# Gather-slot release moved from a dedicated DVE semaphore onto the `summed` and `mixed` counters, with far windows summed before the main window

A Trainium2 kernel in raw Bass, reviewed for correctness before it was run.

## The reference

~~~python
import numpy as np
import jax
import jax.numpy as jnp
def _softmax(x, axis=-1):
    return jax.nn.softmax(x, axis=axis)
def _gelu(x):
    return jax.nn.gelu(x, approximate=True)
def _silu(x):
    return jax.nn.silu(x)
def _sigmoid(x):
    return jax.nn.sigmoid(x)
def _layernorm(x, axis=-1, eps=1e-05):
    m = jnp.mean(x, axis=axis, keepdims=True)
    v = jnp.var(x, axis=axis, keepdims=True)
    return (x - m) / jnp.sqrt(v + eps)
def _scatter_add(tgt, idx, src, axis=0):
    return tgt.at[idx].add(src)
def _segment_sum(src, seg, n):
    return jax.ops.segment_sum(src, seg, n)
kernel_name = 'mk_gnn_resnorm_d4_gnn_r8_1d918b'
def setup_inputs(seed: int=0):
    np.random.seed(seed)
    _w = jnp.asarray
    def _rec_inputs():
        import jax
        import jax.numpy as jnp
        _gk = jax.random.key(seed)
        x = -0.000202 + 1 * jax.random.normal(jax.random.fold_in(_gk, 1), (12500, 64), jnp.float32)
        src = jax.random.randint(jax.random.fold_in(_gk, 2), (200000,), 0, 12500, jnp.int32)
        dst = jax.random.randint(jax.random.fold_in(_gk, 3), (200000,), 0, 12500, jnp.int32)
        _o = jnp.argsort(dst, stable=True)
        src = src[_o]
        dst = dst[_o]
        edge_attr_32 = 0.000216709 + 1.00012 * jax.random.normal(jax.random.fold_in(_gk, 12), (200000, 32), jnp.float32)
        edge_type_16 = jax.random.randint(jax.random.fold_in(_gk, 14), (200000,), 0, 16, jnp.int32)
        return (x, src, dst, edge_attr_32, edge_type_16)
    x, src, dst, edge_attr_32, edge_type_16 = _rec_inputs()
    def _L0_gnn_setup():
        import jax, jax.numpy as jnp
        import numpy as np
        N_NODES = 12500
        N_EDGES = 200000
        IN_DIM = 64
        HIDDEN = 256
        OUT_DIM = 64
        key = jax.random.key(seed)
        ks = jax.random.split(key, 6)
        x = jax.random.normal(ks[0], (N_NODES, IN_DIM), dtype=jnp.float32)
        edge_index = jax.random.randint(ks[1], (2, N_EDGES), 0, N_NODES, dtype=jnp.int64)
        W1 = jax.random.normal(ks[2], (IN_DIM, HIDDEN), dtype=jnp.float32) / np.sqrt(IN_DIM)
        b1 = jnp.zeros((HIDDEN,), dtype=jnp.float32)
        W2 = jax.random.normal(ks[3], (HIDDEN, OUT_DIM), dtype=jnp.float32) / np.sqrt(HIDDEN)
        b2 = jnp.zeros((OUT_DIM,), dtype=jnp.float32)
        return {'x': x, 'edge_index': edge_index, 'W1': W1, 'b1': b1, 'W2': W2, 'b2': b2}
    _L0_gnn_all = _L0_gnn_setup()
    _L0_gnn_in = {k: v for k, v in _L0_gnn_all.items() if k in ('W1', 'b1', 'W2', 'b2')}
    del _L0_gnn_all
    def _L1_gnn_setup():
        import jax, jax.numpy as jnp
        import numpy as np
        N_NODES = 6250
        N_EDGES = 100000
        D_NODE = 64
        D_EDGE = 32
        D_HID = 128
        def _mlp(x, W1, b1, W2, b2):
            return jax.nn.relu(x @ W1 + b1) @ W2 + b2
        key = jax.random.key(seed)
        ks = jax.random.split(key, 12)
        inp = {'nodes': jax.random.normal(ks[0], (N_NODES, D_NODE), dtype=jnp.float32), 'row': jax.random.randint(ks[1], (N_EDGES,), 0, N_NODES, dtype=jnp.int32), 'col': jax.random.randint(ks[2], (N_EDGES,), 0, N_NODES, dtype=jnp.int32), 'edge_features': jax.random.normal(ks[3], (N_EDGES, D_EDGE), dtype=jnp.float32)}
        d_in_msg = 2 * D_NODE + D_EDGE
        inp['mW1'] = jax.random.normal(ks[4], (d_in_msg, D_HID), dtype=jnp.float32) / np.sqrt(d_in_msg)
        inp['mb1'] = jnp.zeros((D_HID,), dtype=jnp.float32)
        inp['mW2'] = jax.random.normal(ks[5], (D_HID, D_NODE), dtype=jnp.float32) / np.sqrt(D_HID)
        inp['mb2'] = jnp.zeros((D_NODE,), dtype=jnp.float32)
        d_in_upd = 2 * D_NODE
        inp['uW1'] = jax.random.normal(ks[6], (d_in_upd, D_HID), dtype=jnp.float32) / np.sqrt(d_in_upd)
        inp['ub1'] = jnp.zeros((D_HID,), dtype=jnp.float32)
        inp['uW2'] = jax.random.normal(ks[7], (D_HID, D_NODE), dtype=jnp.float32) / np.sqrt(D_HID)
        inp['ub2'] = jnp.zeros((D_NODE,), dtype=jnp.float32)
        return inp
    _L1_gnn_all = _L1_gnn_setup()
    _L1_gnn_in = {k: v for k, v in _L1_gnn_all.items() if k in ('mW1', 'mb1', 'mW2', 'mb2', 'uW1', 'ub1', 'uW2', 'ub2')}
    del _L1_gnn_all
    def _L2_gnn_setup():
        import jax, jax.numpy as jnp
        import numpy as np
        N, E = (12500, 200000)
        D_IN, D_HID, D_OUT = (64, 128, 64)
        BN_EPS = 1e-05
        L2_EPS = 1e-12
        def _xavier(key, shape):
            fan_in, fan_out = (shape[0], shape[1])
            a = np.sqrt(6.0 / (fan_in + fan_out)).astype(np.float32)
            return jax.random.uniform(key, shape, jnp.float32, -a, a)
        def _l2norm(h):
            n = jnp.sqrt(jnp.sum(h * h, axis=-1, keepdims=True))
            return h / jnp.maximum(n, L2_EPS)
        def _sage_mean(h, src, dst, Wl, Wr, b):
            msg = h[src]
            agg = jax.ops.segment_sum(msg, dst, num_segments=N)
            cnt = jax.ops.segment_sum(jnp.ones((src.shape[0], 1), h.dtype), dst, num_segments=N)
            mean = agg / jnp.maximum(cnt, 1.0)
            out = mean @ Wl + b + h @ Wr
            return _l2norm(out)
        key = jax.random.key(seed)
        ks = jax.random.split(key, 8)
        x = jax.random.normal(ks[0], (N, D_IN), jnp.float32)
        edge_index = jax.random.randint(ks[1], (2, E), 0, N)
        return dict(x=x, edge_index=edge_index, Wl1=_xavier(ks[2], (D_IN, D_HID)), Wr1=_xavier(ks[3], (D_IN, D_HID)), b1=jnp.zeros((D_HID,), jnp.float32), gamma1=jnp.ones((D_HID,), jnp.float32), beta1=jnp.zeros((D_HID,), jnp.float32), Wl2=_xavier(ks[4], (D_HID, D_OUT)), Wr2=_xavier(ks[5], (D_HID, D_OUT)), b2=jnp.zeros((D_OUT,), jnp.float32))
    _L2_gnn_all = _L2_gnn_setup()
    _L2_gnn_in = {k: v for k, v in _L2_gnn_all.items() if k in ('Wl1', 'Wr1', 'b1', 'gamma1', 'beta1', 'Wl2', 'Wr2', 'b2')}
    del _L2_gnn_all
    def _L3_gnn_setup():
        import jax, jax.numpy as jnp
        import numpy as np
        N_NODES = 6250
        N_EDGES = 100000
        D_IN = 64
        D_OUT = 64
        NUM_RELS = 16
        key = jax.random.key(seed)
        k1, k2, k3, k4, k5 = jax.random.split(key, 5)
        feat = jax.random.normal(k1, (N_NODES, D_IN), dtype=jnp.float32)
        weight = jax.random.normal(k2, (NUM_RELS, D_IN, D_OUT), dtype=jnp.float32) * 0.05
        src = jax.random.randint(k3, (N_EDGES,), 0, N_NODES, dtype=jnp.int32)
        dst = jax.random.randint(k4, (N_EDGES,), 0, N_NODES, dtype=jnp.int32)
        etypes = jax.random.randint(k5, (N_EDGES,), 0, NUM_RELS, dtype=jnp.int32)
        return {'feat': feat, 'weight': weight, 'src': src, 'dst': dst, 'etypes': etypes}
    _L3_gnn_all = _L3_gnn_setup()
    _L3_gnn_in = {k: v for k, v in _L3_gnn_all.items() if k in ('weight',)}
    del _L3_gnn_all
    return {'x': x, 'src': src, 'dst': dst, 'edge_attr_32': edge_attr_32, 'edge_type_16': edge_type_16, 'L0_gnn_W1': _L0_gnn_in['W1'], 'L0_gnn_b1': _L0_gnn_in['b1'], 'L0_gnn_W2': _L0_gnn_in['W2'], 'L0_gnn_b2': _L0_gnn_in['b2'], 'L1_gnn_mW1': _L1_gnn_in['mW1'], 'L1_gnn_mb1': _L1_gnn_in['mb1'], 'L1_gnn_mW2': _L1_gnn_in['mW2'], 'L1_gnn_mb2': _L1_gnn_in['mb2'], 'L1_gnn_uW1': _L1_gnn_in['uW1'], 'L1_gnn_ub1': _L1_gnn_in['ub1'], 'L1_gnn_uW2': _L1_gnn_in['uW2'], 'L1_gnn_ub2': _L1_gnn_in['ub2'], 'L2_gnn_Wl1': _L2_gnn_in['Wl1'], 'L2_gnn_Wr1': _L2_gnn_in['Wr1'], 'L2_gnn_b1': _L2_gnn_in['b1'], 'L2_gnn_gamma1': _L2_gnn_in['gamma1'], 'L2_gnn_beta1': _L2_gnn_in['beta1'], 'L2_gnn_Wl2': _L2_gnn_in['Wl2'], 'L2_gnn_Wr2': _L2_gnn_in['Wr2'], 'L2_gnn_b2': _L2_gnn_in['b2'], 'L3_gnn_weight': _L3_gnn_in['weight']}
def reference(x, src, dst, edge_attr_32, edge_type_16, L0_gnn_W1, L0_gnn_b1, L0_gnn_W2, L0_gnn_b2, L1_gnn_mW1, L1_gnn_mb1, L1_gnn_mW2, L1_gnn_mb2, L1_gnn_uW1, L1_gnn_ub1, L1_gnn_uW2, L1_gnn_ub2, L2_gnn_Wl1, L2_gnn_Wr1, L2_gnn_b1, L2_gnn_gamma1, L2_gnn_beta1, L2_gnn_Wl2, L2_gnn_Wr2, L2_gnn_b2, L3_gnn_weight):
    import jax
    import jax.numpy as jnp
    def _L0_gnn_ref(x, edge_index, W1, b1, W2, b2):
        import jax, jax.numpy as jnp
        import numpy as np
        N_NODES = 12500
        N_EDGES = 200000
        IN_DIM = 64
        HIDDEN = 256
        OUT_DIM = 64
        src, dst = (edge_index[0], edge_index[1])
        aggr = jax.ops.segment_sum(x[src], dst, num_segments=N_NODES)
        h = x + aggr
        h = jax.nn.elu(h @ W1 + b1)
        return h @ W2 + b2
    def _L1_gnn_ref(nodes, row, col, edge_features, mW1, mb1, mW2, mb2, uW1, ub1, uW2, ub2):
        import jax, jax.numpy as jnp
        import numpy as np
        N_NODES = 6250
        N_EDGES = 100000
        D_NODE = 64
        D_EDGE = 32
        D_HID = 128
        def _mlp(x, W1, b1, W2, b2):
            return jax.nn.relu(x @ W1 + b1) @ W2 + b2
        msg_in = jnp.concatenate([nodes[row], nodes[col], edge_features], axis=-1)
        messages = _mlp(msg_in, mW1, mb1, mW2, mb2)
        aggregated = jax.ops.segment_sum(messages, col, num_segments=nodes.shape[0])
        upd_in = jnp.concatenate([nodes, aggregated], axis=-1)
        return _mlp(upd_in, uW1, ub1, uW2, ub2)
    def _L2_gnn_ref(x, edge_index, Wl1, Wr1, b1, gamma1, beta1, Wl2, Wr2, b2):
        import jax, jax.numpy as jnp
        import numpy as np
        N, E = (12500, 200000)
        D_IN, D_HID, D_OUT = (64, 128, 64)
        BN_EPS = 1e-05
        L2_EPS = 1e-12
        def _xavier(key, shape):
            fan_in, fan_out = (shape[0], shape[1])
            a = np.sqrt(6.0 / (fan_in + fan_out)).astype(np.float32)
            return jax.random.uniform(key, shape, jnp.float32, -a, a)
        def _l2norm(h):
            n = jnp.sqrt(jnp.sum(h * h, axis=-1, keepdims=True))
            return h / jnp.maximum(n, L2_EPS)
        def _sage_mean(h, src, dst, Wl, Wr, b):
            msg = h[src]
            agg = jax.ops.segment_sum(msg, dst, num_segments=N)
            cnt = jax.ops.segment_sum(jnp.ones((src.shape[0], 1), h.dtype), dst, num_segments=N)
            mean = agg / jnp.maximum(cnt, 1.0)
            out = mean @ Wl + b + h @ Wr
            return _l2norm(out)
        src, dst = (edge_index[0], edge_index[1])
        h = _sage_mean(x, src, dst, Wl1, Wr1, b1)
        mu = jnp.mean(h, axis=0)
        var = jnp.mean((h - mu) ** 2, axis=0)
        h = gamma1 * (h - mu) * jax.lax.rsqrt(var + BN_EPS) + beta1
        h = jax.nn.relu(h)
        out = _sage_mean(h, src, dst, Wl2, Wr2, b2)
        out = out + x
        return _l2norm(out)
    def _L3_gnn_ref(feat, weight, src, dst, etypes):
        import jax, jax.numpy as jnp
        import numpy as np
        N_NODES = 6250
        N_EDGES = 100000
        D_IN = 64
        D_OUT = 64
        NUM_RELS = 16
        num_rels = weight.shape[0]
        h_src = feat[src]
        msg = jnp.zeros((h_src.shape[0], weight.shape[2]), dtype=feat.dtype)
        for r in range(num_rels):
            mask = etypes == r
            msg = msg + h_src * mask[:, None].astype(feat.dtype) @ weight[r]
        out = jax.ops.segment_sum(msg, dst, num_segments=feat.shape[0])
        return out
    edge_index = jnp.stack([src, dst])
    x = _layernorm(x + _L0_gnn_ref(x, edge_index, L0_gnn_W1, L0_gnn_b1, L0_gnn_W2, L0_gnn_b2), axis=-1)
    x = _layernorm(x + _L1_gnn_ref(x, src, dst, edge_attr_32, L1_gnn_mW1, L1_gnn_mb1, L1_gnn_mW2, L1_gnn_mb2, L1_gnn_uW1, L1_gnn_ub1, L1_gnn_uW2, L1_gnn_ub2), axis=-1)
    x = _layernorm(x + _L2_gnn_ref(x, edge_index, L2_gnn_Wl1, L2_gnn_Wr1, L2_gnn_b1, L2_gnn_gamma1, L2_gnn_beta1, L2_gnn_Wl2, L2_gnn_Wr2, L2_gnn_b2), axis=-1)
    x = _layernorm(x + _L3_gnn_ref(x, L3_gnn_weight, src, dst, edge_type_16), axis=-1)
    return x
_drawn_inputs = setup_inputs
def setup_inputs(seed=0):
    import zlib
    import numpy as np
    out = dict(_drawn_inputs(seed))
    spreads = {'L0_gnn_b1': (0.0, 0.362),
     'L0_gnn_b2': (0.0, 0.314),
     'L1_gnn_mb1': (0.0, 0.1),
     'L1_gnn_mb2': (0.0, 0.1),
     'L1_gnn_ub1': (0.0, 0.562),
     'L1_gnn_ub2': (0.0, 0.316),
     'L2_gnn_b1': (0.0, 0.8),
     'L2_gnn_gamma1': (1.0, 0.6),
     'L2_gnn_beta1': (0.0, 0.8),
     'L2_gnn_b2': (0.0, 0.8)}
    factors = {'L2_gnn_Wl1': 8.0, 'L2_gnn_Wr1': 7.363, 'L2_gnn_Wl2': 7.964, 'L2_gnn_Wr2': 5.671}
    for name, (base, spread) in spreads.items():
        noise = np.random.default_rng([zlib.crc32(name.encode()), seed]).standard_normal(out[name].shape)
        drawn = base * np.exp(spread * noise) if base else spread * noise
        out[name] = jnp.asarray(drawn.astype(out[name].dtype))
    for name, factor in factors.items():
        out[name] = (out[name] * factor).astype(out[name].dtype)
    return out
~~~

## The kernel before

This version passed the check below.

Parts that the change does not touch are left out, as marked.

~~~python
from contextlib import ExitStack
import concourse.bass as bass
from concourse import mybir
from concourse.alu_op_type import AluOpType as ALU
F32 = mybir.dt.float32
I32 = mybir.dt.int32
I16 = mybir.dt.int16
ACT = mybir.ActivationFunctionType
AX = mybir.AxisListType
N = 12500
E = 200000
D = 64
H = 128
DE = 32
R = 16
P = 128
GROUP = 8
SUPER = GROUP * P
SLOTS = 4
SUPERS = -(-E // (SUPER * SLOTS)) * SLOTS
TURNS = SUPERS // SLOTS
CHUNKS = SUPERS * GROUP
UNIT = 250
HALF = UNIT // 2
UNITS = N // UNIT
WIN = P - DE
NPAD = N + P + 44
LAYERS = 5
LN_EPS = 1e-5
BN_EPS = 1e-5
NORM_FLOOR_SQ = 1e-24
RMAX = bass.bass_isa.ReduceOp.max
SPANS_READY, ROWS_READY, PREP_READY, TABLES_READY = 5, 31, 33, 35
ROWS_OUT = 4 * 16
CHAIN = [6, 4, 4, 12, 4]
def gnn_kernel(nc, x, xT, src_c, dst_c, dst_r, type_c, efT, W1, b1, W2, b2, mW1, mb1, mW2T, mb2,
               uW1, ub1, uW2, ub2, Wl1, Wr1, sb1, gamma, beta, Wl2, Wr2, sb2, Wrel, out):
    ctx = ExitStack()
    with ctx:
        def sb(name, shape, dt=F32):
            return ctx.enter_context(nc.sbuf_tensor(name, shape, dt))
        def sem(name):
            return ctx.enter_context(nc.semaphore(name))
        def dram(name, shape, dt=F32):
            return nc.dram_tensor(name, shape, dt, kind="Internal").ap()
# ... lines 46 to 48 left out
        h_tab = dram("h_tab", [N, H])
        rel_tab = dram("rel_tab", [N * R, D])
        dst_rows = dram("dst_rows", [1, (SUPERS + 2) * SUPER], I16)
        X = sb("X", [P, 2 * UNITS, D + 1])
        AGG = sb("AGG", [P, NPAD])
        HT = sb("HT", [P, N])
        INV = sb("INV", [P, 2 * UNITS])
        SRC = sb("SRC", [P, CHUNKS + SLOTS * GROUP], I32)
        IDX3 = sb("IDX3", [P, CHUNKS + SLOTS * GROUP], I32)
        DREL = sb("DREL", [P, SUPERS + 1, GROUP])
        FIRST = sb("FIRST", [P, SUPERS + 2])
        FIRSTP = sb("FIRSTP", [P, SUPERS + 2])
        FIRST_I = sb("FIRST_I", [1, SUPERS + 2], I32)
        WINS_I = sb("WINS_I", [1, SUPERS + 2], I32)
        DONE_I = sb("DONE_I", [1, TURNS + 1], I32)
        IDXB = sb("IDXB", [P, SLOTS, GROUP], I32)
        G = sb("G", [P, SLOTS, GROUP, P])
        OH = sb("OH", [P, 2, GROUP, WIN])
        DCUR = sb("DCUR", [P, GROUP])
        FCUR = sb("FCUR", [P, 1])
        TICK = sb("TICK", [1, SLOTS])
        MIXT = HT[:, 0:2 * SUPER].rearrange("p (b e) -> p b e", b=2)
        o = 2 * SUPER
        MIXW = HT[:, o:o + 2 * H].rearrange("p (b n) -> p b n", b=2)
        o += 2 * H
        MOREW = HT[0:WIN, o:o + H]
        o += H
        HID = HT[:, o:o + 2 * SUPER].rearrange("p (b e) -> p b e", b=2)
        o += 2 * SUPER
        DROW = HT[0:WIN, o:o + SUPER].bitcast(I16).rearrange("p (b e) -> p b e", b=2)
        o += SUPER
        DI = HT[:, o:o + CHUNKS].bitcast(I32)
        o += CHUNKS
        DF = HT[:, o:o + CHUNKS]
        o += CHUNKS
        T1 = HT[:, o:o + CHUNKS].bitcast(I32)
        o += CHUNKS
        DST16 = HT[:, o:o + CHUNKS // 2].bitcast(I16)
        FA = sb("FA", [1, 2, SUPERS])
        IOTA = sb("IOTA", [P, P])
        PIOTA = sb("PIOTA", [P, 1])
        IDENT = sb("IDENT", [P, P])
        ONES = sb("ONES", [P, HALF])
        ZERO = sb("ZERO", [P, UNIT])
# ... lines 93 to 114 left out
        Z = sb("Z", [P, UNIT])
        XU = sb("XU", [P, 2, D + 1])
        IU = sb("IU", [P, 2])
        XT = sb("XT", [D + 1, UNIT])
        POS = sb("POS", [P, 2 * UNIT])
        NEG = sb("NEG", [P, 2 * UNIT])
        HB = POS[:, 0:UNIT]
        Y = sb("Y", [P, 2, H])
        Y2 = sb("Y2", [P, 2, H])
        XS = sb("XS", [P, 2, D])
        ST6 = sb("ST6", [P, 2, 6])
        MV = sb("MV", [P, 2, 2])
        SS = sb("SS", [P, 2])
        VE = sb("VE", [P, 2])
        SQ = sb("SQ", [P, 2])
        RS = sb("RS", [P, 2])
        STG = sb("STG", [P, 2, R * D])
        GH = STG[:, 0, 0:2 * H].rearrange("p (a c) -> p a c", a=2)
        MM = STG[:, 0, 0:2 * SUPERS]
        MR = STG[:, 1, 0:2 * SUPERS]
        BST = sb("BST", [P, UNITS, 6])
        BMV = sb("BMV", [P, 2])
        BT = sb("BT", [P, 4])
        BSC = sb("BSC", [P, 1])
        BSH = sb("BSH", [P, 1])
        BC = sb("BC", [P, 3])
        CROW = sb("CROW", [P, H])
        GROW = sb("GROW", [P, H])
        def pb(name, shape):
            return ctx.enter_context(nc.psum_tensor(name, shape, F32))
        PH = [pb("PH0", [P, SUPER]), pb("PH1", [P, SUPER])]
        PAG = [pb("PAG0", [P, 512]), pb("PAG1", [P, 512])]
        NA = pb("NA", [P, 512])
        NB = pb("NB", [P, 512])
        PT = NB[:, 256:256 + UNIT]
        x_in = sem("x_in")
        src_in = sem("src_in")
        rows_in = sem("rows_in")
        x_loaded = sem("x_loaded")
        loaded = sem("loaded")
        agg_zero = sem("agg_zero")
        zero_ready = sem("zero_ready")
        const_pool = sem("const_pool")
        prep = sem("prep")
        spans_out = sem("spans_out")
        rows_out = sem("rows_out")
        products = sem("products")
        idx_staged = [sem(f"idx_staged{h}") for h in range(SLOTS)]
        gathered = [sem(f"gathered{h}") for h in range(SLOTS)]
        released = sem("released")
        onehot_ready = sem("onehot_ready")
        summed = sem("summed")
        added = sem("added")
        pool_go, act_go, dve_go = sem("pool_go"), sem("act_go"), sem("dve_go")
        pe_go, sp_go = sem("pe_go"), sem("sp_go")
        far_hot = sem("far_hot")
        far_summed = sem("far_summed")
        far_step = sem("far_step")
        ef_in = [sem("ef_in0"), sem("ef_in1")]
        hotT_ready = sem("hotT_ready")
        pre_done = sem("pre_done")
        mixed = sem("mixed")
        relu_done = sem("relu_done")
        more_in = sem("more_in")
        more_hot = sem("more_hot")
        more_done = sem("more_done")
        staged = [sem(f"staged{p}") for p in range(LAYERS)]
        cleared = [sem(f"cleared{p}") for p in range(LAYERS)]
        chain = [sem(f"chain{p}") for p in range(LAYERS)]
        y_ready = [sem(f"y_ready{p}") for p in range(LAYERS)]
# ... lines 185 to 214 left out
        ALL_LOADED = 16 * (len(early) + 1)
        block = ctx.enter_context(nc.Block())
        def rows_of(tab, u):
            return tab[bass.ds(u * UNIT, UNIT), :].rearrange("(a p) c -> p a c", p=HALF)
        def within(at):
            return nc.s_assert_within(at, 0, N)
        def units_of_turn(eng, i):
            return [eng.value_load(DONE_I[0:1, bass.ds(i + k, 1)], min_val=0, max_val=UNITS) for k in range(2)]
        def stage_of_turn(eng, turn_units, node, h):
            lo, hi = turn_units
            with eng.If(hi > lo):
                node(nc.s_assert_within(lo, 0, UNITS - 1), h)
                if h == SLOTS - 1:
                    second = eng.snap(lo + 1)
                    with eng.If(hi > second):
                        units(eng, second, hi, node)
# ... lines 231 to 234 left out
        def first_left(eng):
            return eng.value_load(DONE_I[0:1, TURNS:TURNS + 1], min_val=0, max_val=UNITS)
        STORE = [32, 16, 16, 32, 16]
        def all_stored(p):
# ... lines 239 to 242 left out
        def _(sp):
# ... lines 244 to 258 left out
            def stream(s, b):
                w0 = sp.value_load(FIRST_I[0:1, bass.ds(s, 1)], min_val=0, max_val=N)
                sp.dma_start(MIXT[WIN:P, b, :], efT[:, bass.ds(s * SUPER, SUPER)]).then_inc(ef_in[b], 16)
                sp.dma_start(DROW[:, b, :], dst_rows[:, bass.ds(s * SUPER, SUPER)].to_broadcast([WIN, SUPER]))\
                  .then_inc(ef_in[b], 16)
                sp.dma_start(MIXW[0:WIN, b, :], near_tab[bass.ds(w0, WIN), :]).then_inc(ef_in[b], 16)
                n = sp.value_load(WINS_I[0:1, bass.ds(s, 1)], min_val=1, max_val=P + 4)
                with sp.If(n > 1):
                    with sp.Fori(1, n) as it:
                        sp.reg_add(more, more, 1)
                        sp.wait_ge(more_done, sp.snap(more))
                        sp.dma_start(MOREW, near_tab[bass.ds(within(w0 + it * WIN), WIN), :])\
                          .then_inc(more_in, 16)
                    sp.wait_ge(more_done, sp.snap(sp.snap(more) + 1))
                    sp.sem_inc(sp_go, 1)
            more = sp.alloc_register("sp_more")
            sp.reg_mov(more, 0)
            sp.wait_ge(const_pool, 2)
            sp.wait_ge(src_in, 16)
            for p in range(LAYERS):
                numbers = IDX3 if p == 4 else SRC
                if p == 4:
                    sp.wait_ge(prep, TABLES_READY)
                for h in range(SLOTS if p else 0):
                    sp.wait_ge(gathered[h], 16 * GROUP * TURNS * p)
                    sp.wait_ge(idx_staged[h], 16 * (TURNS + 1) * p)
# ... lines 285 to 291 left out
                with sp.Fori(0, TURNS) as i:
                    for h in range(SLOTS):
                        sp.wait_ge(gathered[h], slot_gathered(p, i))
                        sp.sem_inc(sp_go, 1)
                        sp.dma_start(IDXB[:, h, :], numbers[:, bass.ds(i * (SLOTS * GROUP) + (SLOTS + h) * GROUP, GROUP)])\
                          .then_inc(idx_staged[h], 16)
                        if p == 1:
                            sp.wait_ge(pre_done, i * SLOTS + (h + 2))
                            sp.sem_inc(sp_go, 1)
                            stream(i * SLOTS + (h + 2), h % 2)
            for h in range(SLOTS):
                sp.wait_ge(idx_staged[h], 16 * (TURNS + 1) * LAYERS)
            sp.wait_ge(stored[4], all_stored(4))
        @block.gpsimd
        def _(pool):
            nc.gpsimd.memset(SRC[:, CHUNKS:], 0).then_inc(const_pool, 1)
            nc.gpsimd.memset(IDX3[:, CHUNKS:], 0).then_inc(const_pool, 1)
            nc.gpsimd.iota(IOTA[:, :], [[1, P]], base=0, channel_multiplier=0,
                           allow_small_or_imprecise_dtypes=True).then_inc(const_pool, 1)
            nc.gpsimd.iota(PIOTA[:, :], [[0, 1]], base=0, channel_multiplier=1,
                           allow_small_or_imprecise_dtypes=True).then_inc(const_pool, 1)
            def gathers(p, i, h):
                pool.wait_ge(idx_staged[h], i * 16 + 16 * ((TURNS + 1) * p + 1))
                pool.wait_ge(released, i * SLOTS + (SUPERS * p + h + 1))
                pool.sem_inc(pool_go, 1)
                for j in range(GROUP):
                    pool.indirect_dma_start(
                        out=G[:, h, j, 0:tabs[p].shape[1]], out_offset=None, in_=tabs[p],
                        in_offset=bass.IndirectOffsetOnAxis(ap=IDXB[:, h, j:j + 1], axis=0),
                    ).then_inc(gathered[h], 16)
            tabs = [x, far_tab, x2_tab, h_tab, rel_tab]
            for p in range(LAYERS):
                if p == 1:
                    pool.wait_ge(stored[0], all_stored(0))
                if p == 2:
                    pool.wait_ge(stored[1], all_stored(1))
                if p == 3:
                    pool.wait_ge(stored[2], all_stored(2))
                if p == 4:
                    pool.wait_ge(stored[3], all_stored(3))
                start = 0
                if p == 0:
                    for h in range(SLOTS):
                        gathers(0, 0, h)
                        if h == 0:
                            pool.wait_ge(prep, SPANS_READY)
                            nc.gpsimd.partition_all_reduce(MR, MM, P, RMAX).then_inc(spans_out, 1)
                    start = 1
                with pool.Fori(start, TURNS) as i:
                    for h in range(SLOTS):
                        gathers(p, i, h)
        @block.scalar
        def _(act):
# ... lines 345 to 347 left out
            def flip_copy(p, u):
                m = D + 1 if p == 1 else D
                act.wait_ge(flipped[p], u + 1)
                nc.scalar.activation(XT[0:m, :], PT[0:m, :], ACT.Copy).then_inc(flip_copied[p], 1)
            def tile_free(p, u):
                act.wait_ge(stored[p], u * STORE[p] + STORE[p])
                act.sem_inc(act_go, 1)
            def node0(u, stage):
                if stage == 1:
# ... lines 357 to 384 left out
            def node2(u, stage):
# ... lines 386 to 394 left out
                if stage == 3:
                    act.wait_ge(h_ready, u + 1)
                    act.dma_start(rows_of(h_tab, u), GH[0:HALF, :, :]).then_inc(stored[2], 16)
                    act.wait_ge(l2_flipped, u + 1)
                    act.sem_inc(act_go, 1)
                    nc.scalar.activation(HT[:, bass.ds(u * UNIT, UNIT)], NA[:, 0:UNIT], ACT.Copy).then_inc(l2_kept, 1)
            def node3(u, stage):
                if stage == 0:
                    nc.scalar.activation(HB, HT[:, bass.ds(u * UNIT, UNIT)], ACT.Relu,
                                         bias=BSH[:, 0:1], scale=BSC[:, 0:1]).then_inc(l3_hot, 1)
                if stage == 1:
# ... lines 406 to 414 left out
                if stage == 3:
                    flip_copy(3, u)
                    tile_free(3, u)
                    for a in range(2):
# ... lines 419 to 423 left out
                        act.wait_ge(l3_map_copied, u * 4 + (2 * a + 2))
                        act.dma_start(rel_tab[bass.ds(u * (UNIT * R) + a * (HALF * R), HALF * R), :]
                                      .rearrange("(p r) d -> p (r d)", r=R), STG[0:HALF, a, :]).then_inc(stored[3], 16)
            def node4(u, stage):
# ... lines 428 to 436 left out
            for p in range(LAYERS):
                act.sem_inc(stored[p], STORE[p])
            act.wait_ge(zero_ready, 1)
            nc.scalar.copy(AGG[D:P, 0:N].rearrange("p (u n) -> p u n", n=UNIT),
# ... lines 441 to 444 left out
            act.wait_ge(prep, TABLES_READY)
            act.sem_inc(act_go, 1)
            for p in range(LAYERS):
                if p == 2:
# ... lines 449 to 452 left out
                with act.Fori(0, TURNS) as i:
                    turn_units = units_of_turn(act, i)
                    for h in range(SLOTS):
                        if p == 1:
                            act.wait_ge(mixed, i * SLOTS + (h + 2))
                            nc.scalar.activation(HID[:, h % 2, :], HID[:, h % 2, :], ACT.Relu).then_inc(relu_done, 1)
                        if p == 3:
                            act.wait_ge(bn_shifted, i * SLOTS + (h + 1))
                            nc.scalar.activation(G[:, h, :, :], G[:, h, :, :], ACT.Relu).then_inc(bn_relu, 1)
                        stage_of_turn(act, turn_units, node[p], h)
                left = first_left(act)
                units(act, left, UNITS, node[p])
                if p == 2:
                    batch_norm_root()
        @block.vector
        def _(dve):
            step = [0]
            def link(ins):
                step[0] += 1
                ins.then_inc(prep, 1)
                dve.wait_ge(prep, step[0])
            nc.vector.memset(ONES[:, :], 1.0)
            nc.vector.memset(rows[:, 3 * D:3 * D + H], 0.0)
            nc.vector.memset(G[:, :, :, D:D + 1], 1.0).then_inc(released, SLOTS)
            nc.vector.memset(ZERO[:, :], 0.0).then_inc(zero_ready, 1)
            dve.wait_ge(x_in, 16)
            link(nc.vector.tensor_copy(DF, DI))
            DFv = DF.rearrange("p (s j) -> p s j", j=GROUP)
            link(nc.vector.tensor_reduce(MM[:, 0:SUPERS], DFv, AX.X, ALU.max))
            link(nc.vector.tensor_reduce(MR[:, 0:SUPERS], DFv, AX.X, ALU.min))
            link(nc.vector.tensor_scalar_mul(MM[:, SUPERS:], MR[:, 0:SUPERS], -1.0))
            link(nc.vector.memset(FIRST[:, SUPERS:], 0.0))
            assert step[0] == SPANS_READY
            dve.wait_ge(const_pool, 4)
            link(nc.vector.tensor_scalar(IDENT[:, :], IOTA[:, :], PIOTA[:, 0:1], None, ALU.is_equal))
            dve.wait_ge(spans_out, 1)
            link(nc.vector.memset(WINS_I[:, SUPERS:], 1))
            link(nc.vector.tensor_scalar_mul(FIRST[:, 0:SUPERS], MR[:, SUPERS:], -1.0))
            link(nc.vector.tensor_scalar(FIRSTP[:, :], FIRST[:, :], PIOTA[:, 0:1], None, ALU.add))
            link(nc.vector.tensor_copy(FIRST_I[:, :], FIRST[0:1, :]))
            link(nc.vector.tensor_tensor(DREL[:, 0:SUPERS, :], DFv,
                                         FIRST[:, 0:SUPERS].unsqueeze(2).to_broadcast([P, SUPERS, GROUP]),
                                         ALU.subtract))
            link(nc.vector.tensor_copy(DREL[:, SUPERS, :], DREL[:, 0, :]))
            assert WIN == 3 * 32 and N // 32 < 512
            link(nc.vector.tensor_tensor(FA[:, 0, 0:SUPERS], MR[0:1, 0:SUPERS], FIRST[0:1, 0:SUPERS], ALU.subtract))
            wins = WINS_I[:, 0:SUPERS]
            link(nc.vector.tensor_copy(wins, FA[:, 0, 0:SUPERS]))
            link(nc.vector.tensor_single_scalar(wins, wins, 5, ALU.logical_shift_right))
            link(nc.vector.tensor_scalar(wins, wins, 171.0, None, ALU.mult))
            link(nc.vector.tensor_single_scalar(wins, wins, 9, ALU.logical_shift_right))
            link(nc.vector.tensor_scalar(wins, wins, 1.0, None, ALU.add))
            link(nc.vector.memset(FA[:, :, :], float(N)))
            link(nc.vector.tensor_reduce(FA[:, 0, 0:TURNS], FIRST[0:1, 0:SUPERS].rearrange("p (i h) -> p i h", h=SLOTS),
                                         AX.X, ALU.min))
            a = 0
            for k in (1, 2, 4, 8, 16, 32):
                link(nc.vector.tensor_tensor(FA[:, 1 - a, 0:TURNS], FA[:, a, 0:TURNS], FA[:, a, k:k + TURNS], ALU.min))
                a = 1 - a
            link(nc.vector.tensor_scalar(FA[:, 1 - a, 0:TURNS], FA[:, a, 0:TURNS], -(UNIT - 1) / 2, 1.0 / UNIT,
                                         ALU.add, ALU.mult))
            link(nc.vector.tensor_scalar_max(FA[:, a, 0:TURNS], FA[:, 1 - a, 0:TURNS], 0.0))
            link(nc.vector.tensor_copy(DONE_I[:, 1:], FA[:, a, 0:TURNS]))
            link(nc.vector.memset(DONE_I[:, 0:2], 0))
            dve.wait_ge(rows_in, 16)
            link(nc.vector.tensor_copy(DST16, T1))
            assert step[0] == ROWS_READY, step[0]
            dve.wait_ge(products, 1)
            link(nc.vector.tensor_copy(mu[:, :], NA[:, 0:H]))
            link(nc.vector.tensor_copy(u1[D:D + 1, :], NB[0:1, 0:H]))
            dve.wait_ge(agg_zero, 2)
            dve.sem_inc(mixed, 1)
            dve.sem_inc(added, 2)
            assert step[0] == PREP_READY, step[0]
            def one_hot(b, d):
                return nc.vector.tensor_tensor(OH[:, b, :, :], IOTA[:, 0:WIN].unsqueeze(1).to_broadcast([P, GROUP, WIN]),
                                               d.unsqueeze(2).to_broadcast([P, GROUP, WIN]), ALU.is_equal)
            def targets(s):
                return DREL[:, bass.ds(s, 1), :].rearrange("p a j -> p (a j)")
            one_hot(0, targets(0)).then_inc(onehot_ready, 1)
            dve.wait_ge(src_in, 16)
            dve.wait_ge(loaded, ALL_LOADED)
            link(nc.vector.tensor_scalar(DI, SRC[:, 0:CHUNKS], float(R), None, ALU.mult))
            link(nc.vector.tensor_tensor(IDX3[:, 0:CHUNKS], IDX3[:, 0:CHUNKS], DI, ALU.add))
            assert step[0] == TABLES_READY, step[0]
            far = dve.alloc_register("dve_far")
            steps = dve.alloc_register("dve_steps")
            more = dve.alloc_register("dve_more")
            for reg in (far, steps, more):
                dve.reg_mov(reg, 0)
            def far_link(ins):
                ins.then_inc(far_step, 1)
                dve.reg_add(steps, steps, 1)
                dve.wait_ge(far_step, dve.snap(steps))
                dve.sem_inc(dve_go, 1)
            def add_window(b, m, at):
                dst = AGG[0:m, bass.ds(at, WIN)]
                return nc.vector.tensor_tensor(dst, dst, PAG[b][0:m, 0:WIN], ALU.add)
            def add_super(p, s, h, m):
                b = h % 2
                w0 = dve.value_load(FIRST_I[0:1, bass.ds(s, 1)], min_val=0, max_val=N)
                n = dve.value_load(WINS_I[0:1, bass.ds(s, 1)], min_val=1, max_val=P + 4)
                dve.wait_ge(summed, s + (SUPERS * p + 1))
                dve.wait_ge(added, s + (SUPERS * p + 2))
                add_window(b, m, w0).then_inc(added, 1)
                with dve.If(n > 1):
                    dve.wait_ge(added, s + (SUPERS * p + 3))
                    far_link(nc.vector.tensor_scalar(DCUR[:, :], targets(s), 0.0, None, ALU.add))
                    with dve.Fori(1, n) as it:
                        far_link(nc.vector.tensor_scalar(DCUR[:, :], DCUR[:, :], -float(WIN), None, ALU.add))
                        one_hot(b, DCUR[:, :]).then_inc(far_hot, 1)
                        dve.reg_add(far, far, 1)
                        dve.wait_ge(far_summed, dve.snap(far))
                        far_link(add_window(b, m, within(w0 + it * WIN)))
                if p != 1:
                    release(h)
            def release(h):
                nc.vector.memset(TICK[:, h:h + 1], 0.0).then_inc(released, 1)
            def hot_T(t, b, uses, first=False):
                dve.wait_ge(ef_in[b], uses * 48)
                if not first:
                    dve.wait_ge(pre_done, t)
                dve.sem_inc(dve_go, 1)
                nc.vector.tensor_scalar(MIXT[0:WIN, b, :], DROW[:, b, :], FIRSTP[0:WIN, bass.ds(t, 1)], None,
                                        ALU.is_equal).then_inc(hotT_ready, 1)
            def more_hot_T(t, b):
                n = dve.value_load(WINS_I[0:1, bass.ds(t, 1)], min_val=1, max_val=P + 4)
                with dve.If(n > 1):
                    dve.wait_ge(pre_done, t + 2)
                    far_link(nc.vector.tensor_scalar(FCUR[:, :], FIRSTP[:, bass.ds(t, 1)], 0.0, None, ALU.add))
                    with dve.Fori(1, n) as it:
                        dve.reg_add(more, more, 1)
                        dve.wait_ge(more_done, dve.snap(more))
                        far_link(nc.vector.tensor_scalar(FCUR[:, :], FCUR[:, :], float(WIN), None, ALU.add))
                        nc.vector.tensor_scalar(MIXT[0:WIN, b, :], DROW[:, b, :], FCUR[0:WIN, 0:1], None,
                                                ALU.is_equal).then_inc(more_hot, 1)
                    dve.wait_ge(more_done, dve.snap(dve.snap(more) + 1))
                    dve.sem_inc(dve_go, 1)
            def move(dst, src_):
                return nc.vector.tensor_scalar(dst, src_, 1.0, None, ALU.mult)
# ... lines 593 to 601 left out
            def fetch(p, u, m):
                move(Z[0:m, :], AGG[0:m, bass.ds(u * UNIT, UNIT)])
                if p in (2, 3):
                    move(IU[0:HALF, :], INV[0:HALF, bass.ds(u * 2, 2)])
                last = move(XU[0:HALF, :, :] if p else XU[0:HALF, :, 0:D],
                            X[0:HALF, bass.ds(u * 2, 2), :] if p else X[0:HALF, bass.ds(u * 2, 2), 0:D])
                last.then_inc(staged[p], 1)
                dve.wait_ge(staged[p], u + 1)
                nc.vector.tensor_scalar(AGG[:, bass.ds(u * UNIT, UNIT)], ZERO[:, :], 0.0, None, ALU.add)\
                  .then_inc(cleared[p], 1)
            def layer_norm(p, u, run, n=1, k=0):
                run(nc.vector.bn_stats(ST6[0:HALF, 0, :], Y[0:HALF, 0, 0:D]),
                    nc.vector.bn_stats(ST6[0:HALF, 1, :], Y[0:HALF, 1, 0:D]))
                dve.sem_inc(dve_go, 1)
                run(nc.vector.bn_aggr(MV[0:HALF, 0, :], ST6[0:HALF, 0, :]),
                    nc.vector.bn_aggr(MV[0:HALF, 1, :], ST6[0:HALF, 1, :]))
# ... lines 618 to 626 left out
                if p < 4:
                    dve.wait_ge(x_new[p], u + 1)
                    move(X[0:HALF, bass.ds(u * 2, 2), 0:D], XS[0:HALF, :, :]).then_inc(x_kept[p], 1)
            def inverse_norm(p, u, run, w, n, k):
                y = Y[0:HALF, :, 0:w]
# ... lines 632 to 639 left out
            def node0(u, stage):
# ... lines 641 to 643 left out
                if stage == 1:
# ... lines 645 to 651 left out
                    degree = NB[0:HALF, 508:510]
                    move(X[0:HALF, bass.ds(u * 2, 2), D], degree)
                    run(nc.vector.tensor_scalar(IU[0:HALF, :], degree, 1.0, None, ALU.max))
                    run(nc.vector.reciprocal(SS[0:HALF, :], IU[0:HALF, :]))
                    move(INV[0:HALF, bass.ds(u * 2, 2)], SS[0:HALF, :])
                    dve.wait_ge(l0_pos, u + 1)
                    dve.wait_ge(l0_exp, u + 1)
# ... lines 659 to 677 left out
            def node2(u, stage):
# ... lines 679 to 696 left out
                if stage == 3:
                    dve.wait_ge(l2_kept, u + 1)
                    dve.sem_inc(dve_go, 1)
                    nc.vector.bn_stats(BST[:, bass.ds(u, 1), :].rearrange("p a c -> p (a c)"), NA[:, 0:UNIT])\
                      .then_inc(l2_stats, 1)
            def batch_norm():
# ... lines 703 to 726 left out
            def node3(u, stage):
# ... lines 728 to 733 left out
                if stage == 1:
# ... lines 735 to 738 left out
                    add_normed(run, 0)
                    dve.sem_inc(dve_go, 1)
                if stage == 2:
                    run, done = steps_of(3, u, 5)
# ... lines 743 to 756 left out
            for p in range(LAYERS):
                m = (D + 1, H, D, H, D)[p]
                if p:
                    dve.wait_ge(cleared[p - 1], UNITS)
                    if p != 3:
                        dve.wait_ge(x_kept[p - 1], UNITS)
                    dve.sem_inc(dve_go, 1)
                if p == 1:
                    hot_T(0, 0, 1, first=True)
                    more_hot_T(0, 0)
                with dve.Fori(0, TURNS) as i:
                    turn_units = units_of_turn(dve, i)
                    for h in range(SLOTS):
                        if p == 1:
                            hot_T(i * SLOTS + (h + 1), (h + 1) % 2, i * (SLOTS // 2) + ((h + 1) // 2 + 1))
                            dve.wait_ge(pre_done, i * SLOTS + (h + 2))
                            dve.wait_ge(gathered[h], slot_gathered(p, i))
                            nc.vector.tensor_tensor(HID[:, h % 2, :], PH[h % 2][:, :],
                                                    G[:, h, :, :].rearrange("p j c -> p (j c)"), ALU.add)\
                              .then_inc(mixed, 1)
                            release(h)
                        if p == 3:
                            shift(p, i, h)
                        if h:
                            add_super(p, i * SLOTS + (h - 1), h - 1, m)
                        else:
                            with dve.If(i > 0):
                                add_super(p, nc.s_assert_within(i * SLOTS - 1, 0, SUPERS - 1), SLOTS - 1, m)
                        one_hot((h + 1) % 2, targets(i * SLOTS + (h + 1))).then_inc(onehot_ready, 1)
                        if p == 1:
                            more_hot_T(i * SLOTS + (h + 1), (h + 1) % 2)
                        if h == 0:
                            dve.wait_ge(added, i * SLOTS + (SUPERS * p + 2))
                            dve.sem_inc(dve_go, 1)
                        stage_of_turn(dve, turn_units, node[p], h)
                left = first_left(dve)
                add_super(p, SUPERS - 1, SLOTS - 1, m)
                dve.wait_ge(added, SUPERS * (p + 1) + 2)
                units(dve, left, UNITS, node[p])
                if p == 2:
                    batch_norm()
        @block.tensor
        def _(pe):
            def mm(dst, lhsT, rhs, start=True, stop=True):
                return nc.tensor.matmul(dst, lhsT, rhs, start=start, stop=stop, skip_group_check=True)
            def with_bias(dst, lhsT, rhs, bias):
                mm(dst, lhsT, rhs, stop=False)
                return mm(dst, ONES[0:1, 0:HALF], bias, start=False)
            def half(a):
                return slice(a * HALF, (a + 1) * HALF)
            pe.sem_inc(more_done, 1)
            pe.sem_inc(pre_done, 1)
            pe.wait_ge(loaded, ALL_LOADED)
            mm(NA[:, 0:H], mw2T[:, :], uw1b[:, :])
            mm(NB[0:1, 0:H], mb2c[:, :], uw1b[:, :]).then_inc(products, 1)
            pe.wait_ge(prep, PREP_READY)
            pe.sem_inc(pe_go, 1)
            far = pe.alloc_register("pe_far")
            more = pe.alloc_register("pe_more")
            for reg in (far, more):
                pe.reg_mov(reg, 0)
            def sum_window(p, h, m):
                msg = HID[:, h % 2, :].rearrange("p (j c) -> p j c", j=GROUP) if p == 1 else G[:, h, :, :]
                for j in range(GROUP):
                    last = mm(PAG[h % 2][0:m, 0:WIN], msg[:, j, 0:m], OH[:, h % 2, j, :], j == 0, j == GROUP - 1)
                return last
            def sum_super(p, i, h, n, m):
                pe.wait_ge(onehot_ready, i * SLOTS + (SUPERS * p + h + 1))
                pe.wait_ge(added, i * SLOTS + (SUPERS * p + h + 1))
                if p == 1:
                    pe.wait_ge(relu_done, i * SLOTS + (h + 1))
                elif p == 3:
                    pe.wait_ge(bn_relu, i * SLOTS + (h + 1))
                else:
                    pe.wait_ge(gathered[h], i * (16 * GROUP) + 16 * GROUP * (TURNS * p + 1))
                sum_window(p, h, m).then_inc(summed, 1)
                with pe.If(n > 1):
                    with pe.Fori(1, n) as it:
                        pe.reg_add(far, far, 1)
                        pe.wait_ge(far_hot, pe.snap(far))
                        sum_window(p, h, m).then_inc(far_summed, 1)
            def pre(t, b, uses, first=False):
                n = pe.value_load(WINS_I[0:1, bass.ds(t, 1)], min_val=1, max_val=P + 4)
                pe.wait_ge(ef_in[b], uses * 48)
                pe.wait_ge(hotT_ready, t + 1)
                if not first:
                    pe.wait_ge(mixed, t)
                pe.sem_inc(pe_go, 1)
                for j in range(GROUP):
                    c = slice(j * P, (j + 1) * P)
                    last = mm(PH[b][:, c], MIXT[:, b, c], MIXW[:, b, :], j % 4 == 0, j % 4 == 3)
                last.then_inc(pre_done, 1)
                with pe.If(n > 1):
                    with pe.Fori(1, n) as it:
                        pe.reg_add(more, more, 1)
                        window = pe.snap(more)
                        landed = pe.snap(window * 16)
                        pe.wait_ge(more_in, landed)
                        pe.wait_ge(more_hot, window)
                        for j in range(GROUP):
                            c = slice(j * P, (j + 1) * P)
                            last = mm(PH[b][:, c], MIXT[0:WIN, b, c], MOREW, False, j % 4 == 3)
# ... lines 859 to 863 left out
            def node0(u, stage):
# ... lines 865 to 878 left out
                if stage == 3:
# ... lines 880 to 885 left out
                    pe.wait_ge(l0_maps_copied, u + 1)
                    pe.sem_inc(pe_go, 1)
            def node1(u, stage):
                if stage == 1:
# ... lines 890 to 940 left out
            for p in range(LAYERS):
# ... lines 942 to 944 left out
                with pe.Fori(0, TURNS) as i:
                    turn_units = units_of_turn(pe, i)
                    for h in range(SLOTS):
                        n = pe.value_load(WINS_I[0:1, bass.ds(i * SLOTS + h, 1)], min_val=1, max_val=P + 4)
                        if p == 1:
                            pre(i * SLOTS + (h + 1), (h + 1) % 2, i * (SLOTS // 2) + ((h + 1) // 2 + 1))
# ... lines 951 to 956 left out
def kernel(x, src, dst, edge_attr_32, edge_type_16, L0_gnn_W1, L0_gnn_b1, L0_gnn_W2, L0_gnn_b2,
# ... lines 958 to 987 left out
    args = [nc.dram_tensor(f"in_{name}", a.shape, mybir.dt.from_np(a.dtype), kind="ExternalInput").ap()
            for name, a in arrays.items()]
    out = nc.dram_tensor("out", (N, D), F32, kind="ExternalOutput").ap()
# ... lines 991 to 994 left out
~~~

## The change

The change removes the `released` semaphore and the small `TICK` memsets that existed only to raise it. The Pool engine now learns that a gather slot is free from counters that already exist: `mixed` in layer 1, where the DVE is the last reader of `G`, and `summed` in the other layers. To make `summed` mean that the last read of the slot is over, the extra windows of a wide super are summed first, the one-hot is rebuilt, and the main window is summed last. The start values of `summed` and `mixed` become `SLOTS`, so the first four gathers pass.

~~~diff
--- before.py
+++ after.py
@@ -65,9 +65,8 @@
         G = sb("G", [P, SLOTS, GROUP, P])
         OH = sb("OH", [P, 2, GROUP, WIN])
         DCUR = sb("DCUR", [P, GROUP])
         FCUR = sb("FCUR", [P, 1])
-        TICK = sb("TICK", [1, SLOTS])
         MIXT = HT[:, 0:2 * SUPER].rearrange("p (b e) -> p b e", b=2)
         o = 2 * SUPER
         MIXW = HT[:, o:o + 2 * H].rearrange("p (b n) -> p b n", b=2)
         o += 2 * H
@@ -160,9 +159,8 @@
         rows_out = sem("rows_out")
         products = sem("products")
         idx_staged = [sem(f"idx_staged{h}") for h in range(SLOTS)]
         gathered = [sem(f"gathered{h}") for h in range(SLOTS)]
-        released = sem("released")
         onehot_ready = sem("onehot_ready")
         summed = sem("summed")
         added = sem("added")
         pool_go, act_go, dve_go = sem("pool_go"), sem("act_go"), sem("dve_go")
@@ -311,9 +309,14 @@
             nc.gpsimd.iota(PIOTA[:, :], [[0, 1]], base=0, channel_multiplier=1,
                            allow_small_or_imprecise_dtypes=True).then_inc(const_pool, 1)
             def gathers(p, i, h):
                 pool.wait_ge(idx_staged[h], i * 16 + 16 * ((TURNS + 1) * p + 1))
-                pool.wait_ge(released, i * SLOTS + (SUPERS * p + h + 1))
+                if p == 1:
+                    pool.wait_ge(mixed, i * SLOTS + (h + 1))
+                elif p == 2:
+                    pool.wait_ge(summed, i * SLOTS + (SUPERS * 2 + h + 1))
+                else:
+                    pool.wait_ge(summed, i * SLOTS + (SUPERS * p + h + 1))
                 pool.sem_inc(pool_go, 1)
                 for j in range(GROUP):
                     pool.indirect_dma_start(
                         out=G[:, h, j, 0:tabs[p].shape[1]], out_offset=None, in_=tabs[p],
@@ -472,9 +475,9 @@
                 ins.then_inc(prep, 1)
                 dve.wait_ge(prep, step[0])
             nc.vector.memset(ONES[:, :], 1.0)
             nc.vector.memset(rows[:, 3 * D:3 * D + H], 0.0)
-            nc.vector.memset(G[:, :, :, D:D + 1], 1.0).then_inc(released, SLOTS)
+            nc.vector.memset(G[:, :, :, D:D + 1], 1.0).then_inc(summed, SLOTS)
             nc.vector.memset(ZERO[:, :], 0.0).then_inc(zero_ready, 1)
             dve.wait_ge(x_in, 16)
             link(nc.vector.tensor_copy(DF, DI))
             DFv = DF.rearrange("p (s j) -> p s j", j=GROUP)
@@ -520,9 +523,9 @@
             dve.wait_ge(products, 1)
             link(nc.vector.tensor_copy(mu[:, :], NA[:, 0:H]))
             link(nc.vector.tensor_copy(u1[D:D + 1, :], NB[0:1, 0:H]))
             dve.wait_ge(agg_zero, 2)
-            dve.sem_inc(mixed, 1)
+            dve.sem_inc(mixed, SLOTS)
             dve.sem_inc(added, 2)
             assert step[0] == PREP_READY, step[0]
             def one_hot(b, d):
                 return nc.vector.tensor_tensor(OH[:, b, :, :], IOTA[:, 0:WIN].unsqueeze(1).to_broadcast([P, GROUP, WIN]),
@@ -551,24 +554,25 @@
             def add_super(p, s, h, m):
                 b = h % 2
                 w0 = dve.value_load(FIRST_I[0:1, bass.ds(s, 1)], min_val=0, max_val=N)
                 n = dve.value_load(WINS_I[0:1, bass.ds(s, 1)], min_val=1, max_val=P + 4)
-                dve.wait_ge(summed, s + (SUPERS * p + 1))
+                dve.wait_ge(summed, s + (SUPERS * p + SLOTS + 1))
                 dve.wait_ge(added, s + (SUPERS * p + 2))
                 add_window(b, m, w0).then_inc(added, 1)
+            def far_super(p, s, h, m):
+                b = h % 2
+                n = dve.value_load(WINS_I[0:1, bass.ds(s, 1)], min_val=1, max_val=P + 4)
                 with dve.If(n > 1):
-                    dve.wait_ge(added, s + (SUPERS * p + 3))
+                    w0 = dve.value_load(FIRST_I[0:1, bass.ds(s, 1)], min_val=0, max_val=N)
+                    dve.wait_ge(added, s + (SUPERS * p + 2))
                     far_link(nc.vector.tensor_scalar(DCUR[:, :], targets(s), 0.0, None, ALU.add))
                     with dve.Fori(1, n) as it:
                         far_link(nc.vector.tensor_scalar(DCUR[:, :], DCUR[:, :], -float(WIN), None, ALU.add))
                         one_hot(b, DCUR[:, :]).then_inc(far_hot, 1)
                         dve.reg_add(far, far, 1)
                         dve.wait_ge(far_summed, dve.snap(far))
                         far_link(add_window(b, m, within(w0 + it * WIN)))
-                if p != 1:
-                    release(h)
-            def release(h):
-                nc.vector.memset(TICK[:, h:h + 1], 0.0).then_inc(released, 1)
+                    one_hot(b, targets(s)).then_inc(far_hot, 1)
             def hot_T(t, b, uses, first=False):
                 dve.wait_ge(ef_in[b], uses * 48)
                 if not first:
                     dve.wait_ge(pre_done, t)
@@ -773,16 +777,16 @@
                             dve.wait_ge(gathered[h], slot_gathered(p, i))
                             nc.vector.tensor_tensor(HID[:, h % 2, :], PH[h % 2][:, :],
                                                     G[:, h, :, :].rearrange("p j c -> p (j c)"), ALU.add)\
                               .then_inc(mixed, 1)
-                            release(h)
                         if p == 3:
                             shift(p, i, h)
                         if h:
                             add_super(p, i * SLOTS + (h - 1), h - 1, m)
                         else:
                             with dve.If(i > 0):
                                 add_super(p, nc.s_assert_within(i * SLOTS - 1, 0, SUPERS - 1), SLOTS - 1, m)
+                        far_super(p, i * SLOTS + h, h, m)
                         one_hot((h + 1) % 2, targets(i * SLOTS + (h + 1))).then_inc(onehot_ready, 1)
                         if p == 1:
                             more_hot_T(i * SLOTS + (h + 1), (h + 1) % 2)
                         if h == 0:
@@ -828,14 +832,17 @@
                 elif p == 3:
                     pe.wait_ge(bn_relu, i * SLOTS + (h + 1))
                 else:
                     pe.wait_ge(gathered[h], i * (16 * GROUP) + 16 * GROUP * (TURNS * p + 1))
-                sum_window(p, h, m).then_inc(summed, 1)
                 with pe.If(n > 1):
                     with pe.Fori(1, n) as it:
                         pe.reg_add(far, far, 1)
                         pe.wait_ge(far_hot, pe.snap(far))
                         sum_window(p, h, m).then_inc(far_summed, 1)
+                    pe.reg_add(far, far, 1)
+                    pe.wait_ge(far_hot, pe.snap(far))
+                    pe.sem_inc(pe_go, 1)
+                sum_window(p, h, m).then_inc(summed, 1)
             def pre(t, b, uses, first=False):
                 n = pe.value_load(WINS_I[0:1, bass.ds(t, 1)], min_val=1, max_val=P + 4)
                 pe.wait_ge(ef_in[b], uses * 48)
                 pe.wait_ge(hotT_ready, t + 1)
~~~

## The check

The check is the build for the chip, then a run in the instruction-level simulator with its race detector on. The run must end, and the outputs must be finite and agree with the reference within bounds. The ways it can end:

A. it passes
B. a data race: two accesses to the same memory (SBUF, PSUM or DRAM) that nothing orders, a PSUM bank conflict among them
C. a semaphore race: a wait that different increments can meet, or an increment or clear that is not ordered with a wait and can change what the wait sees
D. deadlock or hang: instructions wait on each other for ever, whether the build finds the cycle, the simulator stops, or the run times out
E. NaN or inf turns up in an output or on the way
F. wrong values: finite, but they differ from the reference by more than the check allows
G. a read of memory that was never written or still holds another tile's data, or an access out of bounds
H. the build refuses the kernel: no space, an operand or instruction that the hardware rules do not allow, or a check of the builder such as low-precision accumulation
I. the chip stops the program with an error

## The review, before the run

Sizes: SUPERS = 196, TURNS = 49, SLOTS = 4. Let s be the super within a layer and g = SUPERS*p + s.

**`summed`.** The memset of `G` adds 4 and PE adds 1 per super, so it reads g+5 after super g. Pool waits for g+1, which means super g-4 was summed. That is the previous user of the slot. The DVE wait became `SUPERS * p + SLOTS + 1`, which is g+5 and correct. PE's first increment follows `gathered[0]`, which follows Pool's wait on the memset, so the two writers of the counter are ordered. The `p == 2` branch equals the `else` branch.

**`mixed` in Pool.** It starts at 4 and reads s+5 after the mix of super s. Pool's `i * SLOTS + (h + 1)` is s+1, so the mix of super s-4 is over. The first four gathers of layer 1 pass on the start value. They are covered by `pool.wait_ge(stored[0], all_stored(0))`, because the leftover units run only after the last `added`.

**`mixed` in its other readers.** This is the place that deserves the least trust. The start value went from 1 to 4, but two older waits keep their numbers.

- ACT: `act.wait_ge(mixed, i * SLOTS + (h + 2))` asks for s+2. With start 1 that was exactly the mix of s. With start 4 the mix of s gives s+5, so the wait guarantees only the mix of s-3.
- For s = 0, 1, 2 the thresholds 2, 3, 4 are met by `dve.sem_inc(mixed, SLOTS)` during setup.
- ACT therefore enters layer 1 and runs `activation(HID[:, h % 2, :], HID[:, h % 2, :], ACT.Relu)` at once. The DVE's mix of super 0 still waits for `pre_done` and for gathers that start only after `stored[0]`.
- Nothing else on ACT holds it. Turn 0 has no units, because `DONE_I[:, 0:2]` is 0.
- ACT's read and write of `HID` and the DVE's write of it are therefore unordered. Engines have separate instruction streams joined only by semaphores (the Trainium skill, "Trainium Architecture — The Big Picture").
- The early Relu also raises `relu_done`. PE's `sum_window` may then read `HID` before the mix, since `onehot_ready` for s is raised one iteration earlier and does not stand in.
- `HID` is a view of `HT` and no shown code writes it before layer 1. The early Relu probably reads NaN, so a NaN or unwritten-read report could compete with the race report.

PE's `pe.wait_ge(mixed, t)` in `pre` is short by 3 as well. `PH[b]` is still covered in practice: `hotT_ready` at t+1 comes from `hot_T(t)`, which the DVE issues after the mix of t-2.

**Far windows, counts.** The DVE raises `far_hot` n-1 times plus once for the rebuilt one-hot, and PE adds n-1 plus 1 to its `far` register. `far_summed` is n-1 on both sides. `PAG` and `OH` are handed over by `far_hot`, `far_summed` and the wait in `far_link`. The `AGG` adds follow `added` >= g+2, which is the previous super.

**Far windows, order in layer 1.** In iteration s the DVE runs `far_super(s)` before `more_hot_T(s+1)`. PE runs `pre(s+1)`, with its `more_hot` waits, apparently before `sum_super(s)`. Two neighbouring supers with n > 1 would lock. With random destinations, 1024 edges span about 64 ± 2 nodes and n > 1 needs a spread of at least 96. This does not arise on these inputs, assuming the padding uses a destination near N.

**Safe.**
- Layer 3 `G` is rewritten in place by `shift` and Relu, but `bn_relu` precedes the sum.
- The ones column of `G` is still ordered before the first gather by `summed`.
- `HID` reuse by the DVE at the mix of super s, after PE's read for super s-2, is covered by the `summed` wait in `add_super(s-2)`.
- With n = 1, layer 0 keeps its former main-sum order.
- Shapes and arithmetic are unchanged, and the extra `value_load` adds little register pressure.

Layer 1's first turn should therefore show ACT and DVE touching `HID` with no order between them.

Chances: A 2%, B 76%, C 3%, D 4%, E 7%, F 2%, G 4%, H 2%, I 0%.

Forecast: B

## The result

The version read memory that it had not written, or went out of bounds.

~~~text
RuntimeError: Attempt to read data for sbuf tensor HT (id: 8) accessed memory that's uninitialized
~~~

## The repair

A later version passed the same check. Against the failing version:

~~~diff
--- before.py
+++ after.py
@@ -306,20 +306,18 @@
             nc.gpsimd.memset(IDX3[:, CHUNKS:], 0).then_inc(const_pool, 1)
             nc.gpsimd.iota(IOTA[:, :], [[1, P]], base=0, channel_multiplier=0,
                            allow_small_or_imprecise_dtypes=True).then_inc(const_pool, 1)
             nc.gpsimd.iota(PIOTA[:, :], [[0, 1]], base=0, channel_multiplier=1,
                            allow_small_or_imprecise_dtypes=True).then_inc(const_pool, 1)
             def gathers(p, i, h):
                 pool.wait_ge(idx_staged[h], i * 16 + 16 * ((TURNS + 1) * p + 1))
                 if p == 1:
                     pool.wait_ge(mixed, i * SLOTS + (h + 1))
-                elif p == 2:
-                    pool.wait_ge(summed, i * SLOTS + (SUPERS * 2 + h + 1))
                 else:
                     pool.wait_ge(summed, i * SLOTS + (SUPERS * p + h + 1))
                 pool.sem_inc(pool_go, 1)
                 for j in range(GROUP):
                     pool.indirect_dma_start(
                         out=G[:, h, j, 0:tabs[p].shape[1]], out_offset=None, in_=tabs[p],
                         in_offset=bass.IndirectOffsetOnAxis(ap=IDXB[:, h, j:j + 1], axis=0),
                     ).then_inc(gathered[h], 16)
             tabs = [x, far_tab, x2_tab, h_tab, rel_tab]
@@ -451,19 +449,19 @@
                 if p == 2:
                     act.wait_ge(ef_in[1], 48 * (SUPERS // 2 + 1))
                 if p == 3:
                     act.wait_ge(bn_ready, 1)
                     act.wait_ge(stored[2], all_stored(2))
                 with act.Fori(0, TURNS) as i:
                     turn_units = units_of_turn(act, i)
                     for h in range(SLOTS):
                         if p == 1:
-                            act.wait_ge(mixed, i * SLOTS + (h + 2))
+                            act.wait_ge(mixed, i * SLOTS + (SLOTS + h + 1))
                             nc.scalar.activation(HID[:, h % 2, :], HID[:, h % 2, :], ACT.Relu).then_inc(relu_done, 1)
                         if p == 3:
                             act.wait_ge(bn_shifted, i * SLOTS + (h + 1))
                             nc.scalar.activation(G[:, h, :, :], G[:, h, :, :], ACT.Relu).then_inc(bn_relu, 1)
                         stage_of_turn(act, turn_units, node[p], h)
                 left = first_left(act)
                 units(act, left, UNITS, node[p])
                 if p == 2:
                     batch_norm_root()
@@ -841,19 +839,19 @@
                     pe.reg_add(far, far, 1)
                     pe.wait_ge(far_hot, pe.snap(far))
                     pe.sem_inc(pe_go, 1)
                 sum_window(p, h, m).then_inc(summed, 1)
             def pre(t, b, uses, first=False):
                 n = pe.value_load(WINS_I[0:1, bass.ds(t, 1)], min_val=1, max_val=P + 4)
                 pe.wait_ge(ef_in[b], uses * 48)
                 pe.wait_ge(hotT_ready, t + 1)
                 if not first:
-                    pe.wait_ge(mixed, t)
+                    pe.wait_ge(mixed, t + (SLOTS - 1))
                 pe.sem_inc(pe_go, 1)
                 for j in range(GROUP):
                     c = slice(j * P, (j + 1) * P)
                     last = mm(PH[b][:, c], MIXT[:, b, c], MIXW[:, b, :], j % 4 == 0, j % 4 == 3)
                 last.then_inc(pre_done, 1)
                 with pe.If(n > 1):
                     with pe.Fori(1, n) as it:
                         pe.reg_add(more, more, 1)
                         window = pe.snap(more)
~~~

## Which parts matter

Each of these was run through the same check:

- only the part of the repair at lines 315 to 316 (from `elif p == 2:`) of the failing version: read memory that it had not written, or went out of bounds, as before
- only the part of the repair at lines 460 to 460 (from `act.wait_ge(mixed, i * SLOTS + (h + 2))`) of the failing version: passed the check
- only the part of the repair at lines 850 to 850 (from `pe.wait_ge(mixed, t)`) of the failing version: read memory that it had not written, or went out of bounds, as before

## Why

**The fault.** `mixed` counts finished mixes in layer 1. The change raised its start from 1 to 4 with `dve.sem_inc(mixed, SLOTS)`, so that Pool's new wait lets the first four gathers through. ACT's wait on the same counter kept its old number:

`act.wait_ge(mixed, i * SLOTS + (h + 2))`

Write s for `i * SLOTS + h`. The threshold is s+2. With start 1, the mix of super s brings `mixed` to s+2, so the wait meant that super s is mixed. With start 4, that mix brings it to s+5, and s+2 shows only that super s-3 is mixed. In turn 0 the thresholds for h = 0, 1, 2 are 2, 3, 4, and the setup increment alone meets all three.

**How the message comes about.**
- ACT finishes its layer 0 units and enters layer 1. At i = 0, h = 0 the wait for 2 is already met, and the in-place Relu on `HID[:, h % 2, :]` may start.
- The DVE's first write of `HID` is the mix of super 0. It waits for `pre_done` and for `gathered[0]`, and Pool issues the layer 1 gathers only after `pool.wait_ge(stored[0], all_stored(0))`.
- `HID` is columns 2432 to 4479 of `HT`. The shown setup writes through `DF`, `DST16` and `DI` lie behind it, so nothing shown has written these columns.

The Relu's read is therefore a read of unwritten bytes of `HT`, the tensor that the message names. PE cannot be the first reader of `HID`: its layer 1 sum waits for `relu_done`, which only the Relu raises. The message names no instruction, so this step rests on the code and on the runs of parts.

**The repair.** The ACT line decides. With `act.wait_ge(mixed, i * SLOTS + (SLOTS + h + 1))` the threshold is s+5, the value that the mix of super s produces. That line alone passed. It is a cure: the Relu again follows the write of the buffer that it reads.

The PE line, `pe.wait_ge(mixed, t + (SLOTS - 1))`, restores a second stale number. In `pre(t)` the old wait for t meant that super t-2 was mixed and `PH[b]` was free. With start 4 that needs t+3. Alone it fails as before, because it does not touch the Relu. The check passes without it, since other order covers `PH`:
- `hotT_ready` for t comes from a DVE instruction issued after the mix of t-2.
- Once ACT's wait is right, `relu_done` for t-2 also follows that mix. PE waits for it in `sum_super`, apparently called before `pre(t)`; the calling lines are left out.

The line makes the intended order explicit again.

Dropping `elif p == 2:` changes nothing, because `SUPERS * 2` equals `SUPERS * p` there. Alone it fails as before.

**Not settled.** Only one error is shown. Whether the race detector would have reported ACT against DVE on `HID`, had the bytes been written earlier, is not run. That the reordered far windows work for neighbouring supers with n > 1 is not shown by a passing run either, since nothing shown says that any super here has n > 1.

## On a chip

By the code it would do harm on a chip: ACT could apply Relu to old bytes in `HID` or to another super's data, raise `relu_done` early, and let PE sum messages not yet mixed or mixed without Relu, giving wrong values with no wait to stop it. The Trainium skill, "Trainium Architecture — The Big Picture", supports this, since engines run in parallel and unsynchronised access to shared memory is a real hazard; no chip run is shown.

## The review in hindsight

The review named the cause exactly: the unchanged `h + 2` in ACT's wait, thresholds 2, 3, 4 met by setup, and the Relu reaching `HID` before the first mix. It also judged rightly that PE's stale wait is covered, which the run with only the ACT line bears out, though in that run `relu_done` orders it as well as the `hotT_ready` that the review named. It chose the wrong letter, B at 76 with G at 4.

The review wrote, rightly, that "a NaN or unwritten-read report could compete with the race report"; the step that went wrong is the forecast after it that the race would show first. The review already held both facts that point the other way. No shown code writes `HID` before layer 1, and the first write waits for gathers behind `stored[0]`, while ACT's read waits for nothing further. So the first of the two accesses to happen is a read of unwritten bytes, and the simulator refuses it before the conflicting write takes place. Placing the two accesses in time would have pointed to G.

## What to carry to other kernels

When a semaphore's start value changes, list every wait on it on every engine and work out again which event each threshold stands for; here one wait that kept its number fell three short and ended the run. A second stale threshold can hide behind other order, as PE's did, so a passing run does not show that every number was updated. When a wait lets a reader go early, ask whether the buffer has ever been written: if it has not, the report may be an uninitialised read and not a race.
